# A change to a kernel

A Trainium2 kernel in raw Bass. Each change is traced through the code before it is run; then its result is given, and at the end why.

## The inputs

From the reference program:

~~~python
kernel_name = 'mk_rec_standalone_d1_rec_r8_527e33'
~~~

The reference program's inputs, by name, type and shape:

~~~text
r_uid: int32 [512]
r_mid: int32 [512]
r_cat: int32 [512]
r_historical_mid: int32 [512, 200]
r_historical_cat: int32 [512, 200]
r_mask: int32 [512, 200]
L0_rec_user_table: float32 [12500, 64]
L0_rec_mat_table: float32 [125000, 64]
L0_rec_cat_table: float32 [1000, 64]
L0_rec_lau_w1: float32 [512, 256]
L0_rec_lau_b1: float32 [256]
L0_rec_lau_w2: float32 [256, 128]
L0_rec_lau_b2: float32 [128]
L0_rec_lau_w3: float32 [128, 1]
L0_rec_lau_b3: float32 [1]
L0_rec_bn0_g: float32 [448]
L0_rec_bn0_b: float32 [448]
L0_rec_mlp_w1: float32 [448, 512]
L0_rec_mlp_b1: float32 [512]
L0_rec_bn1_g: float32 [512]
L0_rec_bn1_b: float32 [512]
L0_rec_mlp_w2: float32 [512, 256]
L0_rec_mlp_b2: float32 [256]
L0_rec_bn2_g: float32 [256]
L0_rec_bn2_b: float32 [256]
L0_rec_mlp_w3: float32 [256, 2]
L0_rec_mlp_b3: float32 [2]
~~~

## The kernel

This version passes the check below. Parts that the changes do not touch are left out, as marked.

~~~python
from collections import namedtuple
from contextlib import ExitStack
import concourse.bass as bass
from concourse import mybir
F32 = mybir.dt.float32
I32 = mybir.dt.int32
BF16 = mybir.dt.bfloat16
F16 = mybir.dt.float16
ALU = mybir.AluOpType
ACT = mybir.ActivationFunctionType
AX = mybir.AxisListType
P = 128
B, T, E = 512, 200, 64
D = 2 * E
C = B // P
H1, H2 = 256, 128
M1 = H1 // P
G = 4
S = B // (4 * G)
# ... lines 20 to 27 left out
GROUPS = (slice(0, 1), slice(1, C))
SPAN = (8, 24)
SINCE = (0, 8)
# ... lines 31 to 38 left out
Plan = namedtuple("Plan", "units halves tiles by_product late windows peel ring pairs")
def firsts(widths):
    return [[(sum(widths[b][g] for b in range(a)), widths[a][g]) for g in range(G)] for a in range(4)]
SORTED = Plan(units=S, halves=1, tiles=(range(0, 4), range(4, 7), range(7, 10), range(10, 13)),
              by_product=(2, 2, 2, 2), late=(1, 1, 2, 2), windows=firsts(WIDTHS), peel=S, ring=4, pairs=2)
GENERAL = Plan(units=2 * S, halves=2, tiles=tuple(range(4 * a, 4 * a + 4) for a in range(4)),
# ... lines 45 to 49 left out
for plan in (SORTED, GENERAL):
# ... lines 51 to 53 left out
class At:
    def __init__(self, plan, base, j):
        self.plan, self.base, self.j = plan, base, j
# ... lines 57 to 60 left out
        self.turn = base * (BODY // 4 // plan.ring) + unit // plan.ring
        self.load_turn = base * (BODY // 4 // LOADS) + unit // LOADS
        self.half = unit % plan.halves
        self.column = base * (BODY // 4 // plan.halves) + unit // plan.halves
        self.within = not isinstance(self.q, int) or 0 <= self.q < 4 * plan.units
    def ago(self, lag):
        return At(self.plan, self.base, self.j - lag)
    def products(self):
        late = self.plan.late is not None and self.n >= LATE
        return (self.plan.late if late else self.plan.by_product)[self.a]
    def made(self):
        stop = sum(self.plan.by_product[:self.a + 1])
        return slice(W * (stop - self.products()), W * stop)
    def arrived(self):
        tiles = 2 * len(self.plan.tiles[self.a])
        if self.plan.late is None:
            return (self.turn + 1) * 16 * (tiles - self.products())
        turns = [At(self.plan, 0, j) for j in range(4 * self.slot + self.a, self.j + 1, 4 * self.plan.ring)]
        return sum(16 * (tiles - t.products()) for t in turns)
    def row(self, g):
        a = self.a if self.plan.halves == 1 else 2 * self.half + self.a // 2
        return P * a + W * g + self.column
def rec_kernel(nc, r_uid, r_mid, r_cat, r_historical_mid, r_historical_cat, r_mask, user_table,
# ... lines 84 to 92 left out
    with ctx:
        ctx.enter_context(nc.allow_non_contiguous_dma(reason="small vectors of parameters"))
        def sb(name, shape, dt=F32):
            return ctx.enter_context(nc.sbuf_tensor(name, shape, dt))
        def bank(name):
            return ctx.enter_context(nc.psum_tensor(name, [P, 512], F32))
        def sem(name):
            return ctx.enter_context(nc.semaphore(name))
# ... lines 101 to 118 left out
        bn1 = sb("bn1", [P, 2, 4])
        bn2 = sb("bn2", [P, 2, 2])
        mw1 = sb("mw1", [P, 4, F1])
        mb1 = sb("mb1", [P, 4])
# ... lines 123 to 131 left out
        turn_of = sb("turn_of", [P, 2, S])
# ... lines 133 to 146 left out
        part = tok_int
# ... lines 148 to 154 left out
        in_turn = sb("in_turn", [P, C, S])
        perm = sb("perm", [P, C, B])
# ... lines 157 to 159 left out
        perm_t = sb("perm_t", [P, 4, B], BF16)
# ... lines 161 to 163 left out
        count_level = sb("count_level", [P, 2 * S])
        own_tok = sb("own_tok", [P, C, D])
        user_tok = sb("user_tok", [P, C, E])
        cur_t = sb("cur_t", [P, B])
        user_t = sb("user_t", [P, B])
        z1_bias = sb("z1_bias", [P, M1, B])
        idx_ring = sb("idx_ring", [P, RINGS, 2, TILES], I32)
        hist_all = sb("hist", [P, SORTED.ring * SORTED.tiles[3].stop * D])
# ... lines 172 to 186 left out
        pooled_t = sb("pooled_t", [P, 2, B])
        spent_t1 = t1[:, :, :, :].rearrange("p k m b -> p (k m b)")
        rank_of = spent_t1[:, 0:2 * B].rearrange("p (k b) -> p k b", k=2)
        key_diag = spent_t1[:, 2 * B:3 * B].rearrange("p (c q) -> p c q", c=C)
        in_class = spent_t1[:, 3 * B:4 * B].rearrange("p (c q) -> p c q", c=C)
# ... lines 192 to 194 left out
        ramp = pooled_t[:, 0, :]
        spent_w = w_row[:, :, :, :].rearrange("p k r n -> p (k r n)")
        edges = spent_w[0:1, 0:5 * G * (W + 8)].rearrange("p (k g x) -> p k g x", k=5, g=G)
        cat_rest = spent_w[0:KP, 0:2 * KC * E].rearrange("p (x k e) -> p x k e", x=2, e=E)
        w3_half = t2[:, 1, 0:P]
        cat_f = t2[0:KP, :, :].rearrange("p x n -> p (x n)")[:, 0:KC * E].rearrange("p (k e) -> p k e", e=E)
        x0 = sb("x0", [P, 4, B])
        tok_wrap = x0[:, :, :].rearrange("p k b -> p (k b)")[:, 0:2 * C * T].rearrange(
            "p (k c t) -> p k c t", k=2, c=C)
        y1 = hist_all[:, 0:4 * B].rearrange("p (m b) -> p m b", m=4)
        x1 = t1[:, :, :, :].rearrange("p k m b -> p (k m) b")
# ... lines 206 to 221 stand in the diff
        in_order = sb("in_order", [P, C, NOUT])
        cat_slots = nc.dram_tensor("cat_slots", [2, P, W * MADE], F16).ap()
        ps_hist = bank("ps_hist")
        ps_z1 = [[bank(f"ps_z1_{k}_{m}") for m in range(M1)] for k in range(2)]
        ps_base, ps_slots = ps_z1[1]
        ps_z2 = bank("ps_z2")
        ps_soft = bank("ps_soft")
        ps_pool = bank("ps_pool")
# ... lines 230 to 307 left out
        pooled_taken = sem("pooled_taken")
        own_steps = sem("own_steps")
        var_ready = sem("var_ready")
        std_ready = sem("std_ready")
        x0_ready = sem("x0_ready")
        x1_ready = sem("x1_ready")
        x2_ready = sem("x2_ready")
        mlp1_done = sem("mlp1_done")
        mlp2_done = sem("mlp2_done")
        mlp3_done = sem("mlp3_done")
        scale_ready = sem("scale_ready")
        result_ready = sem("result_ready")
        normed = sem("normed")
        ordered = sem("ordered")
        order_ready = sem("order_ready")
        stored = sem("stored")
        block = ctx.enter_context(nc.Block())
        LOADED_MLP = 16 * 15
        CONSTS = 6
        PACK, SPREAD = 19, (22, 20)
        def hist_ring(plan):
            size = plan.ring * plan.tiles[3].stop * D
            return hist_all[:, 0:size].rearrange("p (r u d) -> p r u d", r=plan.ring, d=D)
# ... lines 331 to 333 left out
        def walk(eng, plan, tick, then=None):
            quarters = 4 * plan.units
            peel = 4 * plan.peel
            for t in range(peel):
                tick(At(plan, 0, t))
                if then is not None:
# ... lines 340 to 346 left out
        def wait(eng, semaphore, count):
            if not isinstance(count, int) or count > 0:
                eng.wait_ge(semaphore, count)
        def counting(eng, semaphore):
            count = 0
            def chain(ins, more=False):
                nonlocal count
                count += 1
                ins.then_inc(semaphore, 1)
                if not more:
                    eng.wait_ge(semaphore, count)
            return chain
        def spread_loop(sp, plan):
            made = W * sum(plan.by_product)
            def load(t):
                wait(sp, one_hot_ready, 4 * (t.n - LOADS + 1))
                if plan.halves == 1:
                    turn = 1 if t.n >= SINCE[1] else 0
                else:
                    turn = t.half
                rows = cat_slots[turn].rearrange("(g s) x -> s g x", g=G)[bass.ds(t.column, 1), :, 0:made]
                sp.dma_start(cat_rows[:, t.load, :, 0:made], rows.broadcast_to([KP, G, made]))\
                  .then_inc(cats_loaded[t.load], 16)
            def store(turn):
                sp.wait_ge(small_ready, turn + 1)
                sp.dma_start(cat_slots[turn, :, 0:made], cat_small[:, turn, 0:made]).then_inc(cat_stored, 16)
                sp.wait_ge(cat_stored, 16 * (turn + 1))
            store(0)
            if plan.halves == 2:
                store(1)
            for n in range(min(plan.peel, plan.units)):
                load(At(plan, 0, 4 * n))
                if plan.halves == 1 and n == SINCE[1] - 2:
                    store(1)
            if plan.peel < plan.units:
                with sp.Fori(4 * plan.peel // BODY, 4 * plan.units // BODY) as i:
# ... lines 383 to 385 left out
        def _(sp):
            for k, src in enumerate((r_uid, r_mid, r_cat)):
                sp.dma_start(own_raw[:, k, :], src.rearrange("(p c) -> p c", c=C)).then_inc(loaded_own, 16)
            for k, src in enumerate((r_historical_mid, r_historical_cat)):
# ... lines 390 to 397 left out
            for k, src in enumerate((bn0_g, bn0_b)):
# ... lines 399 to 401 left out
            for k, (g1, g2) in enumerate(((bn1_g, bn2_g), (bn1_b, bn2_b))):
                sp.dma_start(bn1[:, k, :], g1.rearrange("(c p) -> p c", p=P)).then_inc(loaded_mlp, 16)
# ... lines 404 to 406 left out
            sp.dma_start(mb1[:, :], mlp_b1.rearrange("(m p) -> p m", p=P)).then_inc(loaded_mlp, 16)
# ... lines 408 to 424 left out
        def gather_loop(pool, plan):
            hist = hist_ring(plan)
            def unit(base, j):
# ... lines 428 to 431 left out
                for a in range(4):
                    count = At(plan, base, 4 * j + a).products()
                    for u in plan.tiles[a]:
                        gather(pool, hist[:, t.slot, u, 0:E], mat_table, idx_ring[:, t.slot, 0, u:u + 1],
                               gathered[t.slot][a])
                        if u >= plan.tiles[a].stop - count:
# ... lines 438 to 440 left out
            for n in range(min(plan.peel, plan.units)):
                unit(0, n)
            if plan.peel == plan.units:
                return
            with pool.Fori(1, 4 * plan.units // BODY) as i:
# ... lines 446 to 448 left out
        def _(pool):
# ... lines 450 to 454 left out
            pool.iota(later_key[:, :], [[-1, C]], base=B - 1, channel_multiplier=-C,
# ... lines 456 to 460 left out
            for a in range(4):
                for g in range(G):
                    first, width = SORTED.windows[a][g]
                    pool.memset(edges[:, 0, g, 2 * a:2 * a + 2], float(first))
# ... lines 465 to 473 left out
            for k in range(2):
                pool.iota(turn_of[:, k, :], [[1, S]], base=-SINCE[k] - SPAN[k], channel_multiplier=0,
# ... lines 476 to 478 left out
            for a in range(4):
# ... lines 480 to 487 left out
                for k in range(2):
                    columns = rank_of[:, k, a * P:(a + 1) * P].rearrange("p (g s) -> p g s", g=G)
                    last = pool.iota(columns[:, :, SINCE[k]:SINCE[k] + SPAN[k]], [[SPAN[k] * step, G], [1, SPAN[k]]],
# ... lines 491 to 501 left out
            pool.tensor_tensor(w_cur[:, :], w1_raw[:, 0, :], w1_raw[:, 2, :], ALU.add).then_inc(params_ready, 1)
            pool.tensor_tensor(w_base, w1_raw[:, 1, :], w1_raw[:, 2, :], ALU.subtract).then_inc(params_ready, 1)
# ... lines 504 to 508 left out
        def mlp1(pe, m, chunks):
            for k in chunks:
                size = CHUNKS[k][1]
                last = pe.matmul(ps_z1[m // 2][m % 2][:, :], mw1[0:size, k, m * P:(m + 1) * P],
                                 x0[0:size, k, :], start=(k == 0), stop=(k == 3))
            return last
        def hold(pe, bank, count):
            for _ in range(count):
                pe.matmul(bank[:, :], perm_t[:, 0, 0:P], perm_t[:, 0, :], start=True, stop=True)
        def spread(pe, bank_of, kind, rows, window_of):
            for a in range(4):
                for g in range(G):
                    first, width, column = window_of(a, g)
                    if column is None:
                        continue
                    for c in range(rows.start, rows.stop):
                        last = pe.matmul(bank_of[W * g:W * (g + 1), first:first + width],
# ... lines 526 to 530 left out
        def tensor_loop(pe, plan):
            quarters = 4 * plan.units
            last_tile = plan.tiles[3].stop
            hist, hist_t = hist_ring(plan), hist_pair(plan)
            def tick(t):
                z = t.ago(2)
                if z.within:
                    wait(pe, hist_taken, z.q + 1)
                    wait(pe, w_row_ready, z.q + 1)
                    for m in range(M1):
                        wait(pe, t1_ready, M1 * (z.q - 1) + m + 1)
                        at = 0
                        for g in range(G):
                            first, width = plan.windows[z.a][g]
                            last = pe.matmul(ps_z1[0][m][:, at:at + width], w_row[:, z.two, g, m * P:(m + 1) * P],
                                             hist_t[:, z.pair, g, first:first + width], start=True, stop=True)
# ... lines 547 to 549 left out
                if z.within:
# ... lines 551 to 554 left out
                    for g in range(G):
                        first, width = plan.windows[z.a][g]
                        last = pe.matmul(ps_soft[W * g:W * (g + 1), first:first + width],
                                         w3_alt[:, :, :].rearrange("p i x -> p (i x)"),
                                         t2[:, z.two, at:at + width], start=True, stop=True)
                        at += width
# ... lines 561 to 569 stand in the diff
                    wait(pe, cats_taken, z.q + 1)
                    for k, u in enumerate(plan.tiles[z.a]):
                        last = pe.transpose(ps_hist[:, k * P:(k + 1) * P], hist[:, z.slot, u, :], ident[:, :])
                    last.then_inc(hist_flipped, 1)
                z = t.ago(8)
                if z.a == 0 and z.within:
                    wait(pe, pooled_taken, z.n)
# ... lines 577 to 585 left out
                if z.within:
# ... lines 587 to 589 left out
                    for m in range(M1):
                        last = pe.matmul(ps_z2[:, 0:total], w2_sb[:, m, :], t1[:, z.two, m, 0:total],
# ... lines 592 to 597 left out
                if t.within:
                    wait(pe, one_hot_ready, t.q + 1)
                    wait(pe, hist_taken, t.q)
                    for u in range(t.products()):
                        for chunk in range(KC):
                            last = pe.matmul(ps_hist[:, u * 3 * E:(u + 1) * 3 * E],
# ... lines 604 to 607 left out
                if isinstance(t.q, int) and t.q == quarters + 2:
                    pe.wait_ge(x0_ready, 2)
                    pe.wait_ge(t1_ready, M1 * quarters)
                    pe.wait_ge(loaded_mlp, LOADED_MLP)
                    pe.wait_ge(w_row_ready, quarters)
# ... lines 613 to 622 stand in the diff
                    spread(pe, ps_slots, 1, GROUPS[1], sorted_window)
                if plan.halves == 1 and t == SPREAD[0]:
                    pe.wait_ge(slots_turned, 3)
                    pe.wait_ge(small_ready, 2)
                    spread(pe, ps_slots, 0, GROUPS[1], sorted_window)
            walk(pe, plan, tick, then)
        def flip_own(pe):
# ... lines 630 to 633 left out
            for c in range(C):
                last = pe.matmul(ps_hist[:, :], own_tok[:, c, :], perm[:, c, :], start=(c == 0), stop=(c == C - 1))
# ... lines 636 to 639 left out
            for m in range(M1):
                last = pe.matmul(ps_z1[1][m][:, :], w_cur[:, m * P:(m + 1) * P], cur_t[:, :], start=True, stop=True)
# ... lines 642 to 648 left out
        def _(pe):
            pe.wait_ge(consts_ready, CONSTS)
            pe.wait_ge(tables_ready, 1)
            for k in range(5):
                last = pe.matmul(ps_hist[:, k:k + 1], edges[:, k, :, :].rearrange("a g x -> a (g x)")[:, 0:P],
# ... lines 654 to 660 left out
            for m in range(M1):
                pe.matmul(ps_z2[:, 0:1], w2_sb[:, m, :], ones[:, 0:1], start=(m == 0), stop=(m == M1 - 1))
            pe.matmul(ps_z2[:, 1:2], w3_half, ones[:, 0:1], start=True, stop=True).then_inc(sums_done, 1)
            pe.wait_ge(members_ready, 2)
            for c in range(C):
                last = pe.matmul(ps_pool[:, 0:S], in_class[:, c, :], in_turn[:, c, :],
# ... lines 667 to 672 left out
            for a in range(4):
                for c in range(C):
                    last = pe.transpose(ps_z1[a // 2][a % 2][:, c * P:(c + 1) * P], perm[:, c, a * P:(a + 1) * P],
# ... lines 676 to 678 left out
            with pe.If(pe.value_load(most[0:1, 0:1], min_val=0, max_val=T + P) > P):
# ... lines 680 to 682 left out
                for h in range(2):
                    for kind in (1, 0):
                        spread(pe, ps_z1[h][kind], kind, slice(0, C), lambda a, g: (
                            SLOTS * (a - 2 * h), SLOTS, P * a + W * g if a // 2 == h else None))
                pe.wait_ge(members_ready, 4)
                for h in range(2):
                    for c in range(C):
                        last = pe.matmul(ps_soft[:, h * S:(h + 1) * S], in_class[:, c, :] if h == 0 else
# ... lines 691 to 699 left out
            with pe.Else():
                pe.wait_ge(perm_taken, 4)
                pe.wait_ge(biases_ready, 3)
                hold(pe, ps_z2, 8)
                pe.wait_ge(tok_ready, 1)
                for kind in (1, 0):
                    spread(pe, ps_z1[0][kind], kind, GROUPS[0], sorted_window)
# ... lines 707 to 713 left out
                tensor_loop(pe, SORTED)
            pe.wait_ge(x0_ready, 3)
            mlp1(pe, 0, (2,))
            pe.wait_ge(x0_ready, 4)
# ... lines 718 to 724 stand in the diff
                                 start=(k == 0), stop=(k == 3))
            for k, m in ((0, 0), (1, 0), (0, 1), (1, 1), (2, 0)):
                mlp2(k, m)
# ... lines 728 to 741 stand in the diff
                    last = pe.matmul(ps_order[:, c * 3 * NOUT:(c + 1) * 3 * NOUT], perm_t[:, a, c * P:(c + 1) * P],
                                     result_parts[:, a, :, :].rearrange("p x n -> p (x n)"),
                                     start=(a == 0), stop=(a == 3))
            last.then_inc(ordered, 1)
        def std(act, first, count, turn):
            cols = slice(first, first + count)
            act.wait_ge(var_ready, turn)
            act.activation(bn_std[:, cols], bn_mv[:, cols, 1], ACT.Sqrt, bias=eps_col[:, :]).then_inc(std_ready, 1)
        def take_own(act):
            act.wait_ge(own_flipped, 1)
            act.activation(cur_t[:, :], ps_hist[:, :], ACT.Copy).then_inc(cur_ready, 1)
            for m in range(M1):
                act.wait_ge(shared_done, 1 + m)
                act.activation(z1_bias[:, m, :], ps_z1[1][m][:, :], ACT.Identity, scale=0.5,
                               bias=b1_half[:, m:m + 1]).then_inc(setup_done, 1)
# ... lines 757 to 760 left out
        def take_cats(act, plan, turn, bank):
            for a in range(4):
                made, stop = At(plan, 0, a).made(), W * plan.tiles[a].stop
                last = act.activation(cat_small[:, turn, made], bank[:, stop - (made.stop - made.start):stop], ACT.Copy)
            last.then_inc(small_ready, 1)
        def scalar_loop(act, plan):
            per_unit = plan.tiles[3].stop
            hist_t = hist_pair(plan)
            def copy_idx(t):
                wait(act, pooled, t.n - plan.ring + 1)
                if plan.halves == 1:
                    turn = 1 if not isinstance(t.n, int) or t.n >= SINCE[1] else 0
                else:
                    turn = t.half
                act.activation(idx_ring[:, t.slot, :, 0:per_unit],
                               turned[:, :, turn, bass.ds(t.column, per_unit, W)],
                               ACT.Copy).then_inc(idx_copied, 1)
            def tick(t):
                if isinstance(t.q, int) and t.q == 5:
                    std(act, 0, 2, 1)
                z = t.ago(2)
                if z.within:
                    wait(act, z2_done, z.q - 1)
                    for m in range(M1):
                        wait(act, z1_done, M1 * z.q + m + 1)
                        if plan.halves == 2:
                            act.nop(nofuse=True)
                        at = 0
                        for g in range(G):
                            width = plan.windows[z.a][g][1]
                            last = act.activation(t1[:, z.two, m, at:at + width], ps_z1[0][m][:, at:at + width],
                                                  ACT.Tanh, scale=0.5,
                                                  bias=z1_bias[:, m, bass.ds(z.row(g), 1)])
# ... lines 794 to 796 left out
                if z.within:
# ... lines 798 to 800 left out
                    act.activation(hist_t[:, z.pair, :, W * tiles.start:W * tiles.stop].rearrange(
                        "p g (u c) -> p u g c", c=W),
                        ps_hist[:, 0:P * len(tiles)].rearrange("p (u g c) -> p u g c", g=G, c=W),
                        ACT.Copy).then_inc(hist_taken, 1)
                z = t.ago(3)
                if z.within:
# ... lines 807 to 809 left out
                    act.activation(t2[:, z.two, 0:total], ps_z2[:, 0:total], ACT.Tanh, bias=z2_bias[:, :],
                                   scale=0.25).then_inc(t2_ready, 1)
                z = t.ago(7)
                if z.a == 0 and z.within:
                    wait(act, neg_scores_ready, z.n + 1)
                    wait(act, weights_ready, z.n)
                    act.activation(exps[:, 0:per_unit * W], neg_scores[:, 0:per_unit * W], ACT.Exp, scale=-1.0,
                                   bias=neg_max[:, :], accum_out=exp_sum[:, :]).then_inc(exps_ready, 1)
# ... lines 818 to 825 left out
            if plan.halves == 1:
                act.wait_ge(slots_spread, 1)
                take_cats(act, plan, 0, ps_z1[0][1])
                act.wait_ge(slots_turned, 2)
            else:
                take_own(act)
                for h in range(2):
                    act.wait_ge(slots_spread, 2 * h + 1)
                    take_cats(act, plan, h, ps_z1[h][1])
# ... lines 835 to 837 left out
            if plan.halves == 1:
                take_own(act)
            if plan.halves == 2:
                act.wait_ge(counted, 2)
                act.activation(count_level[:, :].rearrange("p (s h) -> p h s", h=2),
                               ps_soft[:, 0:2 * S].rearrange("p (h s) -> p h s", h=2),
                               ACT.Copy, scale=BIG).then_inc(levels_ready, 1)
            def then(t):
                if plan.halves == 1 and t == SPREAD[1] + 1:
                    act.wait_ge(slots_spread, 3)
                    take_cats(act, plan, 1, ps_slots)
                if plan.halves == 1 and t == SPREAD[0] + 1:
# ... lines 850 to 852 left out
        def _(act):
            act.dma_start(tok_raw[:, 2, :, :], r_mask.rearrange("(p c) t -> p c t", c=C)).then_inc(loaded_mask, 16)
            act.wait_ge(edges_turned, 1)
            act.activation(edge_col[:, :], ps_hist[:, 0:5], ACT.Copy).then_inc(edges_ready, 1)
# ... lines 857 to 862 left out
            for c in range(C):
                act.activation(key_diag[:, c, :], ident[:, :], ACT.Copy, scale=sort_key[:, c:c + 1])                   .then_inc(diag_ready, 1)
            act.wait_ge(keys_spread, 1)
            for c in range(C):
                others = ps_soft[:, 0:P] if c == 0 else ps_soft[:, P:B]
                if c > 0:
                    act.wait_ge(ahead_ready, c)
                act.activation(signs[:, 0:P if c == 0 else B - P], others, ACT.Sign, scale=-1.0,
                               bias=sort_key[:, c:c + 1], accum_out=ahead[:, c:c + 1]).then_inc(ahead_ready, 1)
            act.wait_ge(loaded_lau, 96)
            act.activation(w3_col[:, :], w3_sb[:, :], ACT.Copy, scale=0.5).then_inc(halved, 1)
            act.activation(b1_half[:, :], b1_col[:, :], ACT.Copy, scale=0.5).then_inc(halved, 1)
            act.activation(b2_half[:, :], b2_col[:, :], ACT.Copy, scale=0.5).then_inc(halved, 1)
            act.wait_ge(halved, 3)
            act.activation(w3_half, ones[:, :], ACT.Copy, scale=w3_col[:, :]).then_inc(halved, 1)
            act.wait_ge(cleared, 2)
            act.activation(w3_alt[:, :, 0], ones[:, 0:W // 2], ACT.Copy, scale=w3_col[:, :]).then_inc(biases_ready, 1)
            act.wait_ge(sums_done, 1)
            act.activation(z2_bias[:, :], ps_z2[:, 0:1], ACT.Identity, scale=0.25,
                           bias=b2_half[:, :]).then_inc(biases_ready, 1)
            act.activation(score_bias[:, :], ps_z2[:, 1:2], ACT.Identity, bias=b3_all[:, :]).then_inc(biases_ready, 1)
            act.wait_ge(rank_ready, 2)
            act.wait_ge(tables_ready, 3)
            for c in range(1, C):
                if c > 1:
                    act.wait_ge(perm_rest, c - 1)
                act.activation(apart[:, :], rank_of[:, 1, :], ACT.Abs, scale=-1.0,
                               bias=rank[:, c:c + 1]).then_inc(abs_ready, 1)
                act.wait_ge(abs_ready, c)
                act.activation(perm[:, c, :], apart[:, :], ACT.Relu, scale=-1.0,
                               bias=ones[:, 0:1]).then_inc(perm_rest, 1)
            act.wait_ge(counted, 1)
            act.wait_ge(excess_ready, 1)
            act.activation(count_level[:, 0:S], ps_pool[:, 0:S], ACT.Copy, scale=BIG).then_inc(levels_ready, 1)
            for a in range(4):
                act.wait_ge(perm_turned, a + 1)
                act.activation(perm_t[:, a, :], ps_z1[a // 2][a % 2][:, :], ACT.Copy).then_inc(perm_taken, 1)
            act.wait_ge(biases_ready, 3)
            act.wait_ge(most_ready, 1)
            with act.If(act.value_load(most[0:1, 0:1], min_val=0, max_val=T + P) > P):
# ... lines 903 to 921 stand in the diff
                    dve.wait_ge(done, turn + k + 1)
                chain(dve.bn_stats(bn_raw[:, first + k, :], x), k < len(sources) - 1)
            for k in range(len(sources)):
                last = dve.bn_aggr(bn_mv[:, first + k, :], bn_raw[:, first + k, :])
            last.then_inc(var_ready, 1)
            dve.wait_ge(var_ready, MOMENTS.index(first) + 1)
        def gains(dve, chain, first, count, affine, own, bias=None):
            cols, these = slice(first, first + count), slice(own, own + count)
# ... lines 930 to 957 stand in the diff
        assert len(HALF_SHIFTS) == PACK < SPREAD[1] < SPREAD[0] - 1 < 4 * (SINCE[1] - SORTED.ring) + 6
        def prepare(dve, chain, tok_group):
            group = GROUPS[tok_group]
            for k, size in enumerate((NM, NC)):
                chain(dve.tensor_scalar(tok_wrap[:, k, group, :], tok_raw[:, k, group, :], 0, size,
                                        ALU.is_lt, ALU.mult), True)
                chain(dve.tensor_scalar(tok_int[:, k, group, :], tok_raw[:, k, group, :], -size, size - 1,
                                        ALU.max, ALU.min), True)
            for c in range(group.start, group.stop):
                chain(dve.tensor_tensor_scan(gap[:, c, :], ones_t[:, :], mask_f[:, c, :], 0.0,
                                             ALU.add, ALU.subtract), c < group.stop - 1)
        def start_group(dve, chain, tok_group):
            group = GROUPS[tok_group]
            for k in range(2):
                chain(dve.tensor_tensor(tok_int[:, k, group, :], tok_int[:, k, group, :],
                                        tok_wrap[:, k, group, :], ALU.add), True)
            chain(dve.tensor_tensor(shift[:, 0, group, :], gap[:, group, :], mask_f[:, group, :], ALU.mult))
# ... lines 975 to 977 left out
        def shift_group(dve, chain, tok_group, bit, halves=range(2)):
            group = GROUPS[tok_group]
            at = (slice(None), group)
            by, old, new = 1 << bit, bit % 2, 1 - bit % 2
            if 0 in halves:
# ... lines 983 to 985 left out
            if 1 in halves and bit < BITS - 1:
                chain(dve.scalar_tensor_tensor(out=shift[:, new, group, :], in0=moving[at], scalar=0,
                                               in1=shift[:, old, group, :], op0=ALU.is_equal, op1=ALU.mult))
                chain(dve.copy_predicated(shift[:, new, group, 0:T - by], moving[:, group, by:T],
                                          shift[:, old, group, by:T]))
        def end_group(dve, chain, tok_group):
            group = GROUPS[tok_group]
            chain(dve.tensor_single_scalar(part[:, 0, group, :], key[:, group, :], CAT_BITS,
                                           ALU.logical_shift_right), True)
            chain(dve.tensor_single_scalar(part[:, 1, group, :], key[:, group, :], (1 << CAT_BITS) - 1,
                                           ALU.bitwise_and))
            for k in range(2):
                last = dve.tensor_copy(tok[:, k, group, 0:T], part[:, k, group, :])
            last.then_inc(tok_ready, 1)
        def level_slots(dve, chain, column):
            chain(dve.tensor_scalar(neg_scores[:, :], ramp[:, :], edge_col[:, column:column + 1], 0.5,
                                    ALU.subtract, ALU.add))
            chain(dve.tensor_scalar(exps[:, :], neg_scores[:, :], 0.0, NEVER, ALU.is_lt, ALU.mult))
            chain(dve.scalar_tensor_tensor(out=slot_level[:, :], in0=neg_scores[:, :], scalar=-BIG,
                                           in1=exps[:, :], op0=ALU.mult, op1=ALU.add))
        def turn_slots(dve, turn, kind, bank, width):
            dve.wait_ge(slots_spread, 2 * turn + 2 - kind)
            if kind == 1:
                dve.wait_ge(small_ready, turn + 1)
            dve.transpose(turned[:, kind, turn, 0:width], bank[:, 0:width]).then_inc(slots_turned, 1)
        def vector_loop(dve, plan):
            units = plan.units
            width = W * plan.tiles[3].stop
            hist = hist_ring(plan)
            own_chain = counting(dve, own_steps)
            def tick(t):
                z = t.ago(1)
                if z.within:
                    count, last = z.products(), plan.tiles[z.a].stop
                    wait(dve, cats_done, z.q + 1)
                    wait(dve, pooled, z.n - plan.ring + 1)
                    dve.tensor_reduce(hist[:, z.slot, last - count:last, E:D],
                                      ps_hist[:, 0:count * 3 * E].rearrange("p (u a e) -> p u e a", a=3, e=E),
                                      AX.X, ALU.add).then_inc(cats_taken, 1)
                z = t.ago(8)
                if z.a == 0 and z.within:
                    wait(dve, exps_ready, z.n + 1)
                    wait(dve, pooled, z.n)
                    dve.tensor_scalar(safe_sum[:, :], exp_sum[:, :], edge_col[:, 2 + plan.halves:3 + plan.halves], None,
                                      ALU.add).then_inc(safe_sum_ready, 1)
# ... lines 1031 to 1035 left out
                    dve.tensor_scalar(exps[:, 0:width], exps[:, 0:width], inv_sum[:, :], None,
                                      ALU.mult).then_inc(exps_scaled, 1)
# ... lines 1038 to 1040 left out
                if t.within:
                    count = t.products()
# ... lines 1043 to 1045 left out
                    for chunk in range(KC):
                        last = dve.tensor_scalar(one_hot[:, t.two, chunk, 0:count * P].rearrange(
                            "p (k g c) -> p k g c", g=G, c=W), cats,
                                                 cat_id[0:KP, chunk:chunk + 1], None, ALU.is_equal)
                    last.then_inc(one_hot_ready, 1)
                if isinstance(t.q, int) and t.q == 4:
                    dve.wait_ge(user_ready, 1)
                    moments(dve, own_chain, 0, [user_t[:, :], cur_t[:, :]])
# ... lines 1054 to 1059 stand in the diff
                                      count_level[:, bass.ds(z.n, 1)], score_bias[:, :],
                                      ALU.add, ALU.min).then_inc(mask_term_ready, 1)
                    wait(dve, scores_done, 4 * (z.n + 1))
                    wait(dve, exps_ready, z.n)
                    wait(dve, mask_term_ready, z.n + 1)
                    dve.nop(nofuse=True)
                    dve.tensor_tensor_reduce(out=neg_scores[:, 0:width], in0=ps_soft[:, 0:width],
                                             in1=mask_term[:, 0:width], scale=-1.0, scalar=CLAMP,
                                             op0=ALU.add, op1=ALU.min,
                                             accum_out=neg_max[:, :]).then_inc(neg_scores_ready, 1)
                z = t.ago(1)
                if z.within:
# ... lines 1072 to 1074 left out
                    for g in range(G):
                        last = dve.scalar_tensor_tensor(out=w_row[:, z.two, g, :], in0=w_prod,
                                                        scalar=cur_t[:, bass.ds(z.row(g), 1)],
                                                        in1=ps_base[:, 0:H1], op0=ALU.mult, op1=ALU.add)
                    last.then_inc(w_row_ready, 1)
                z = t.ago(9)
                if z.a == 0 and z.within:
                    wait(dve, rows_flipped, z.n + 1)
                    rows = 4 // plan.halves
                    to = pooled_t[:, :, :].rearrange("p k (a g s) -> p k a g s", a=4, g=G)
                    to = to[:, :, rows * z.half:rows * (z.half + 1), :, bass.ds(z.column, 1)]
# ... lines 1086 to 1088 left out
                    last.then_inc(pooled_taken, 1)
            group_chain = counting(dve, group_steps)
            def then(t):
                if t == 0:
                    dve.wait_ge(cur_ready, 1)
                    dve.wait_ge(setup_done, M1)
                    dve.tensor_copy(ps_base[:, 0:H1], w_base).then_inc(base_ready, 1)
                    dve.wait_ge(tables_ready, 4)
                    dve.wait_ge(edges_ready, 1)
                    dve.wait_ge(base_ready, 1)
                    level_slots(dve, group_chain, 0 if plan.halves == 1 else 2)
                if plan.halves == 2:
                    return
                if t == 1:
                    prepare(dve, group_chain, 1)
                if t == 2:
                    start_group(dve, group_chain, 1)
                if t < PACK:
                    for half in HALF_SHIFTS[t]:
                        shift_group(dve, group_chain, 1, half // 2, (half % 2,))
                if t == PACK:
                    end_group(dve, group_chain, 1)
# ... lines 1111 to 1113 left out
            if plan.halves == 2:
                group_chain(dve.memset(tok[:, :, :, T:], 0.0), True)
                prepare(dve, group_chain, 1)
                start_group(dve, group_chain, 1)
                for half in range(2 * BITS):
                    shift_group(dve, group_chain, 1, half // 2, (half % 2,))
                end_group(dve, group_chain, 1)
                dve.wait_ge(counted, 1)
                dve.wait_ge(keys_spread, 1)
                for h, to in enumerate((in_class, key_diag)):
# ... lines 1124 to 1127 left out
                for h in range(2):
                    for kind in (1, 0):
                        turn_slots(dve, h, kind, ps_z1[h][kind], width)
                dve.wait_ge(levels_ready, 2)
            else:
                for kind in (1, 0):
                    turn_slots(dve, 0, kind, ps_z1[0][kind], width)
            dve.wait_ge(loaded_cat, 16)
            own_chain(dve.tensor_copy(cat_part[:, :, 0, :], cat_f))
            own_chain(dve.tensor_tensor(cat_rest[:, 0, :, :], cat_f, cat_part[:, :, 0, :], ALU.subtract))
            own_chain(dve.tensor_copy(cat_part[:, :, 1, :], cat_rest[:, 0, :, :]))
            own_chain(dve.tensor_tensor(cat_rest[:, 1, :, :], cat_rest[:, 0, :, :], cat_part[:, :, 1, :], ALU.subtract))
            own_chain(dve.tensor_copy(cat_part[:, :, 2, :], cat_rest[:, 1, :, :]))
            dve.sem_inc(parts_ready, 1)
            dve.wait_ge(params_ready, 2)
            dve.wait_ge(biases_ready, 3)
# ... lines 1144 to 1149 stand in the diff
            chain(dve.memset(user_t[E:P, :], 0.0), True)
            chain(dve.memset(bn0[E:P, :, 0:1], 0.0), True)
            chain(dve.memset(turned[:, :, :, SORTED.tiles[3].stop * W:], 0.0), True)
            dve.memset(rank_of[:, :, :], -1.0).then_inc(cleared, 1)
            dve.memset(w3_alt[:, :, :], 0.0).then_inc(cleared, 1)
            dve.wait_ge(loaded_own, 48)
            for k, size in enumerate((NU, NM, NC)):
                chain(dve.tensor_scalar(own_wrap[:, k, :], own_raw[:, k, :], 0, size, ALU.is_lt, ALU.mult), k < 2)
            chain(dve.tensor_tensor(own_sum[:, :, :], own_wrap[:, :, :], own_raw[:, :, :], ALU.add))
            for k, size in enumerate((NU, NM, NC)):
# ... lines 1160 to 1166 left out
            dve.scalar_tensor_tensor(out=sort_key[:, :], in0=counts[:, :], scalar=float(B), in1=later_key[:, :],
                                     op0=ALU.mult, op1=ALU.add).then_inc(sort_key_ready, 1)
# ... lines 1169 to 1173 left out
            for k, group in enumerate(GROUPS):
                rows = P * (group.stop - group.start)
                dve.tensor_scalar(rank[:, group], ahead[:, group], -0.5, (rows - 1) / 2,
                                  ALU.mult, ALU.add).then_inc(rank_ready, 1)
# ... lines 1178 to 1180 left out
            chain(dve.tensor_reduce(row_class[:, :], reached[:, :, :], AX.X, ALU.add))
            for k, group in enumerate(GROUPS):
                chain(dve.scalar_tensor_tensor(out=row_turn[:, group], in0=row_class[:, group], scalar=-float(SPAN[k]),
                                               in1=rank[:, group], op0=ALU.mult, op1=ALU.add), k == 0)
# ... lines 1185 to 1188 left out
            for c in range(C):
                last = dve.tensor_scalar(in_turn[:, c, :], turn_of[:, min(c, 1), :], row_turn[:, c:c + 1],
                                         counts[:, c:c + 1], ALU.is_equal, ALU.mult)
# ... lines 1192 to 1197 left out
            chain(dve.tensor_reduce(fullest[:, :], ps_pool[:, 0:S], AX.X, ALU.max))
            dve.tensor_scalar(excess[:, :], fullest[:, :], edge_col[:, 1:2], 0.0,
                              ALU.subtract, ALU.max).then_inc(excess_ready, 1)
# ... lines 1201 to 1206 left out
                shift_group(dve, chain, 0, bit)
            end_group(dve, chain, 0)
            chain(dve.tensor_reduce(stack[:, :], ident[:, :].rearrange("p (g i) -> p i g", i=W), AX.X, ALU.add), True)
            with dve.If(dve.value_load(most[0:1, 0:1], min_val=0, max_val=T + P) > P):
# ... lines 1211 to 1230 stand in the diff
            dve.wait_ge(normed, 5)
            leaky(x2[:, 0, :], y2[:, 0, :]).then_inc(x2_ready, 1)
            gains(dve, chain, 9, 1, bn2, 1, mb2)
            dve.wait_ge(normed, 6)
            leaky(x2[:, 1, :], y2[:, 1, :]).then_inc(x2_ready, 1)
            dve.wait_ge(mlp3_done, 1)
            chain(dve.tensor_tensor(half_out[:, :, :], ps_out[0][:, 0:4 * NOUT].rearrange("p (a n) -> p a n", a=4),
                                    mb3[:, :].rearrange("p (a n) -> p a n", a=1).broadcast_to([P, 4, NOUT]), ALU.add))
            dve.wait_ge(mlp3_done, 2)
            chain(dve.tensor_tensor(result[:, :, :], half_out[:, :, :],
                                    ps_out[1][:, 0:4 * NOUT].rearrange("p (c n) -> p c n", c=4), ALU.add))
            parts = [result_parts[:, :, x, :] for x in range(3)]
            chain(dve.tensor_copy(parts[0], result[:, :, :]))
            chain(dve.tensor_tensor(result_rest[:, :, :], result[:, :, :], parts[0], ALU.subtract))
            chain(dve.tensor_copy(parts[1], result_rest[:, :, :]))
            dve.tensor_tensor(parts[2], result_rest[:, :, :], parts[1], ALU.subtract).then_inc(result_ready, 1)
            dve.wait_ge(ordered, 1)
            dve.tensor_reduce(in_order[:, :, :], ps_order[:, 0:C * 3 * NOUT].rearrange(
                "p (c x n) -> p c n x", c=C, x=3), AX.X, ALU.add).then_inc(order_ready, 1)
# ... lines 1250 to 1252 left out
def kernel(**inputs):
# ... lines 1254 to 1262 left out
    out = nc.dram_tensor("out", (B, NOUT), F32, kind="ExternalOutput").ap()
# ... lines 1264 to 1266 left out
~~~

## The check

Each version is built for the chip and then run in the instruction-level simulator with its race detector on. The run must end, and the outputs must be finite and agree with the reference within bounds. A version can fail by a data race, a semaphore race, a deadlock, NaN or inf, wrong values, a read of memory that it has not written, or a refusal by the build. The simulator fills memory that was never written with NaN and refuses most reads of bytes that still belong to an earlier tile.

## Change 1, to the kernel above

~~~diff
--- before.py
+++ after.py
@@ -206,16 +206,16 @@
         y2 = hist_all[:, 4 * B:6 * B].rearrange("p (m b) -> p m b", m=2)
         x2 = t2
         bn_raw = sb("bn_raw", [P, 10, 6])
+        bn_pooled = sb("bn_pooled", [P, 2, 12])
         bn_mv = sb("bn_mv", [P, 10, 2])
         eps_col = sb("eps_col", [P, 1])
         bn_mean = sb("bn_mean", [P, 10])
         bn_gm = sb("bn_gm", [P, 10])
-        bn_gb = sb("bn_gb", [P, 10])
+        bn_over = sb("bn_over", [P, 10])
         bn_inv = sb("bn_inv", [P, 10])
         bn_off = sb("bn_off", [P, 10])
         bn_std = sb("bn_std", [P, 10])
         bn_scale = sb("bn_scale", [P, 10])
-        bn_shift = sb("bn_shift", [P, 10])
         half_out, result, result_rest = [spent_w[:, k * 4 * NOUT:(k + 1) * 4 * NOUT].rearrange(
             "p (a n) -> p a n", a=4) for k in range(3)]
         result_parts = sb("result_parts", [P, 4, 3, NOUT], BF16)
@@ -561,9 +561,9 @@
                     last.then_inc(scores_done, 1)
                 if isinstance(t.q, int) and t.q == quarters + 3:
                     mlp1(pe, 0, (1,))
-                    mlp1(pe, 1, (0,))
+                    mlp1(pe, 1, (0, 1))
                     pe.wait_ge(hist_taken, quarters)
-                    hold(pe, ps_hist, 5)
+                    hold(pe, ps_hist, 3)
                 z = t.ago(1)
                 if z.within:
                     wait(pe, gathered[z.slot][z.a], z.arrived())
@@ -613,10 +613,8 @@
                     pe.wait_ge(slots_turned, 4)
                     mlp1(pe, 0, (0,))
                 if isinstance(t.q, int) and t.q == quarters + LAG - 1:
-                    mlp1(pe, 1, (1,))
                     mlp1(pe, 2, (0, 1))
                     mlp1(pe, 3, (0, 1))
-                    hold(pe, ps_hist, 6)
             def then(t):
                 if plan.halves == 1 and t == SPREAD[1]:
                     pe.wait_ge(tok_ready, 2)
@@ -718,7 +716,6 @@
             mlp1(pe, 0, (3,)).then_inc(mlp1_done, 1)
             for m in range(1, 4):
                 mlp1(pe, m, range(2, 4)).then_inc(mlp1_done, 1)
-            hold(pe, ps_hist, 7)
             def mlp2(k, m):
                 pe.wait_ge(x1_ready, k + 1)
                 return pe.matmul((ps_z2, ps_hist)[m][:, :], mw2[:, k, m * P:(m + 1) * P], x1[:, k, :],
@@ -728,14 +725,14 @@
             mlp2(3, 0).then_inc(mlp2_done, 1)
             mlp2(2, 1)
             mlp2(3, 1).then_inc(mlp2_done, 1)
-            hold(pe, ps_z1[0][0], 8)
+            hold(pe, ps_z1[0][0], 3)
             for k in range(2):
                 pe.wait_ge(x2_ready, k + 1)
                 for a in range(4):
                     last = pe.matmul(ps_out[k][:, a * NOUT:(a + 1) * NOUT], x2[:, k, a * P:(a + 1) * P], mw3[:, k, :],
                                      start=True, stop=True)
                 last.then_inc(mlp3_done, 1)
-                hold(pe, ps_z1[0][0], (8, 3)[k])
+                hold(pe, ps_z1[0][0], (4, 3)[k])
             pe.wait_ge(result_ready, 1)
             for c in range(C):
                 for a in range(4):
@@ -903,19 +900,17 @@
                 scalar_loop(act, GENERAL)
             with act.Else():
                 scalar_loop(act, SORTED)
-            def scaled(turn, first, outs, banks):
-                act.wait_ge(scale_ready, turn)
-                for k, (y, ps) in enumerate(zip(outs, banks)):
-                    act.activation(y, ps[:, :], ACT.Identity, scale=bn_scale[:, first + k:first + k + 1],
-                                   bias=bn_off[:, first + k:first + k + 1]).then_inc(normed, 1)
+            def scaled(k, y, bank):
+                act.wait_ge(scale_ready, k + 1)
+                act.activation(y, bank[:, :], ACT.Identity, scale=bn_scale[:, 4 + k:5 + k],
+                               bias=bn_off[:, 4 + k:5 + k]).then_inc(normed, 1)
             std(act, 2, 2, 2)
-            for half in range(2):
-                ms = (2 * half, 2 * half + 1)
-                std(act, 4 + ms[0], 2, 3 + half)
-                scaled(1 + half, 4 + ms[0], [y1[:, m, :] for m in ms], [ps_z1[half][m % 2] for m in ms])
+            for m in range(4):
+                std(act, 4 + m, 1, 3 + m)
+                scaled(m, y1[:, m, :], ps_z1[m // 2][m % 2])
             for m in range(2):
-                std(act, 8 + m, 1, 5 + m)
-                scaled(3 + m, 8 + m, [y2[:, m, :]], [(ps_z2, ps_hist)[m]])
+                std(act, 8 + m, 1, 7 + m)
+                scaled(4 + m, y2[:, m, :], (ps_z2, ps_hist)[m])
         def moments(dve, chain, first, sources, done=None, turn=0):
             for k, x in enumerate(sources):
                 if done is not None:
@@ -930,28 +925,32 @@
             gamma, mean = affine[:, 0, these], bn_mv[:, cols, 0]
             if bias is not None:
                 chain(dve.tensor_tensor(bn_mean[:, cols], mean, bias[:, these], ALU.add))
-                mean = bn_mean[:, cols]
-                chain(dve.tensor_tensor(bn_gb[:, cols], gamma, bias[:, these], ALU.mult), True)
+                chain(dve.tensor_tensor(bn_over[:, cols], bias[:, these], bn_mean[:, cols], ALU.subtract))
+                mean = bn_over[:, cols]
             chain(dve.tensor_tensor(bn_gm[:, cols], gamma, mean, ALU.mult), True)
             dve.wait_ge(std_ready, MOMENTS.index(first) + 1)
             chain(dve.reciprocal(bn_inv[:, cols], bn_std[:, cols]))
             for k in range(count):
                 col = slice(first + k, first + k + 1)
-                chain(dve.scalar_tensor_tensor(out=bn_shift[:, col], in0=bn_gm[:, col], scalar=bn_inv[:, col],
-                                               in1=affine[:, 1, own + k:own + k + 1],
-                                               op0=ALU.mult, op1=ALU.subtract), True)
-            chain(dve.tensor_tensor(bn_scale[:, cols], gamma, bn_inv[:, cols], ALU.mult))
-            if bias is not None:
-                for k in range(count):
-                    col = slice(first + k, first + k + 1)
-                    last = dve.scalar_tensor_tensor(out=bn_off[:, col], in0=bn_gb[:, col], scalar=bn_inv[:, col],
-                                                    in1=bn_shift[:, col], op0=ALU.mult, op1=ALU.subtract)
+                last = dve.scalar_tensor_tensor(out=bn_off[:, col], in0=bn_gm[:, col], scalar=bn_inv[:, col],
+                                                in1=affine[:, 1, own + k:own + k + 1],
+                                                op0=ALU.mult, op1=ALU.subtract if bias is None else ALU.add)
+                chain(last, True)
+            last = dve.tensor_tensor(bn_scale[:, cols], gamma, bn_inv[:, cols], ALU.mult)
+            if bias is None:
+                chain(last)
+            else:
                 last.then_inc(scale_ready, 1)
-        MOMENTS = (0, 2, 4, 6, 8, 9)
+        MOMENTS = (0, 2, 4, 5, 6, 7, 8, 9)
+        def pooled_moments(dve, chain, part):
+            turns = (slice(0, S - 1), slice(S - 1, S))[part]
+            for k in range(2):
+                columns = pooled_t[:, k, :].rearrange("p (r s) -> p r s", s=S)[:, :, turns]
+                chain(dve.bn_stats(bn_pooled[:, k, 6 * part:6 * part + 6], columns), k == 0 or part == 0)
         def norm_inputs(dve, chain, first, sources):
             gains(dve, chain, first, 2, bn0, first)
             for k, x in enumerate(sources, first):
-                dve.tensor_scalar(x0[:, k, :], x, bn_scale[:, k:k + 1], bn_shift[:, k:k + 1],
+                dve.tensor_scalar(x0[:, k, :], x, bn_scale[:, k:k + 1], bn_off[:, k:k + 1],
                                   ALU.mult, ALU.subtract).then_inc(x0_ready, 1)
         BITS = (T - 1).bit_length()
         HALF_SHIFTS = [range(0)] * 3 + [range(half, half + 1) for half in range(2 * BITS)]
@@ -1054,6 +1053,9 @@
                 if isinstance(t.q, int) and t.q == 6:
                     dve.wait_ge(loaded_mlp, LOADED_MLP)
                     norm_inputs(dve, own_chain, 0, [user_t[:, :], cur_t[:, :]])
+                if plan.halves == 1 and t.q == 4 * units + 2:
+                    dve.wait_ge(pooled_taken, units - 1)
+                    pooled_moments(dve, own_chain, 0)
                 z = t.ago(7)
                 if z.a == 0 and z.within:
                     dve.tensor_scalar(mask_term[:, 0:width], slot_level[:, 0:width],
@@ -1144,6 +1146,10 @@
             dve.wait_ge(levels_ready, 1)
             walk(dve, plan, tick, then)
             dve.wait_ge(pooled_taken, units)
+            if plan.halves == 2:
+                pooled_moments(dve, own_chain, 0)
+            pooled_moments(dve, own_chain, 1)
+            dve.wait_ge(pooled_taken, units)
         @block.vector
         def _(dve):
             chain = counting(dve, vec)
@@ -1211,20 +1217,22 @@
                 vector_loop(dve, GENERAL)
             with dve.Else():
                 vector_loop(dve, SORTED)
-            moments(dve, chain, 2, [pooled_t[:, 0, :], pooled_t[:, 1, :]])
+            for k in range(2):
+                last = dve.bn_aggr(bn_mv[:, 2 + k, :], bn_pooled[:, k, :])
+            last.then_inc(var_ready, 1)
+            dve.wait_ge(var_ready, 2)
             norm_inputs(dve, chain, 2, [pooled_t[:, 0, :], pooled_t[:, 1, :]])
             def leaky(out_, in_):
                 return dve.scalar_tensor_tensor(out=out_, in0=in_, scalar=0.1, in1=in_, op0=ALU.mult, op1=ALU.max)
             ps_y1 = [ps_z1[m // 2][m % 2][:, :] for m in range(4)]
-            moments(dve, chain, 4, ps_y1[0:2], mlp1_done, 0)
-            gains(dve, chain, 4, 2, bn1, 0, mb1)
-            moments(dve, chain, 6, ps_y1[2:4], mlp1_done, 2)
-            dve.wait_ge(normed, 1)
-            leaky(x1[:, 0, :], y1[:, 0, :]).then_inc(x1_ready, 1)
-            gains(dve, chain, 6, 2, bn1, 2, mb1)
-            for m in range(1, 4):
-                dve.wait_ge(normed, m + 1)
-                leaky(x1[:, m, :], y1[:, m, :]).then_inc(x1_ready, 1)
+            for m in range(4):
+                moments(dve, chain, 4 + m, [ps_y1[m]], mlp1_done, m)
+                if m > 0:
+                    dve.wait_ge(normed, m)
+                    leaky(x1[:, m - 1, :], y1[:, m - 1, :]).then_inc(x1_ready, 1)
+                gains(dve, chain, 4 + m, 1, bn1, m, mb1)
+            dve.wait_ge(normed, 4)
+            leaky(x1[:, 3, :], y1[:, 3, :]).then_inc(x1_ready, 1)
             moments(dve, chain, 8, [ps_z2[:, :]], mlp2_done, 0)
             gains(dve, chain, 8, 1, bn2, 0, mb2)
             moments(dve, chain, 9, [ps_hist[:, :]], mlp2_done, 1)
~~~

### Trace

1. Hunks, in order.
 - Buffers: adds `bn_pooled` [P,2,12]; `bn_gb` becomes `bn_over`; `bn_shift` goes.
 - PE at `quarters + 3`: `mlp1(pe, 1, (0, 1))`, hold on `ps_hist` 5 to 3.
 - PE at `quarters + LAG - 1`: m=1 chunk 1 and a hold of 6 go.
 - PE tail: hold of 7 on `ps_hist` goes; holds on `ps_z1[0][0]` shrink to 3, 4 and 3.
 - ACT: four single-column `std`/`scaled` turns for layer 1, two for layer 2; `var_ready`, `std_ready` and `scale_ready` renumbered.
 - `gains`: new formula and new increment site; `MOMENTS` has eight entries; `pooled_moments` is new; `norm_inputs` reads `bn_off`.
 - `vector_loop`: early statistics at `t.q == 4 * units + 2`, the remainder after the walk.
 - DVE tail: `bn_aggr` from `bn_pooled`, then a per-m loop.

2. Buffers. The new tensor is 2*12*4 = 96 bytes per partition, and one [P,10] tensor of 40 bytes goes. Growth is 56 bytes. The total cannot be formed from the printed lines. No printed line still uses `bn_gb` or `bn_shift`.

3. PE, m=1 chunk 1 moved earlier. Is `x0[:, 1, :]` ready? `pe.wait_ge(x0_ready, 2)` stands at `quarters + 2`, and the tick `quarters + 3` already ran `mlp1(pe, 0, (1,))` on that chunk. Bank `ps_z1[0][1]` gets start at k=0, then k=1, then k=2 and 3 at the tail through `range(2, 4)`. Each chunk appears once. For m=2 and 3: (0, 1), then 2 and 3. For m=0: (0), (1), (2), (3). All four sums are complete, and no group shares a bank with another.

4. Removed holds. Each hold writes junk with start=True and is read by nobody. Did one provide ordering? No semaphore hangs on them. `ps_hist` is next written by `mlp2(0, 1)`, start at k=0, after `pe.wait_ge(hist_taken, quarters)` has covered the ACT read. The DVE reads of product results in that bank are behind `cats_taken`, which PE waits for before each transpose.

5. The hold on `ps_z1[0][0]` after `mlp2(3, 1)`: have its readers finished? DVE statistics on bank 0 precede `scale_ready` 1, the ACT read of the bank precedes `normed` 1, and `x1_ready` 1 comes after that. PE has waited for `x1_ready` 4. The overwrite is ordered.

6. `var_ready` by hand. `moments(0)` gives 1, pooled 2, m=0..3 give 3, 4, 5, 6, then 7 and 8. ACT waits: `std(0,2,1)`, `std(2,2,2)`, `std(4+m,1,3+m)` = 3..6, `std(8+m,1,7+m)` = 7, 8. `MOMENTS.index(first) + 1`: 0→1, 2→2, 4→3, 5→4, 6→5, 7→6, 8→7, 9→8. These match both for `var_ready` and for `std_ready`.

7. `scale_ready` and `normed`. `gains` with a bias adds one each for 4, 5, 6, 7, 8, 9: totals 1..6. `scaled(k)` waits k+1, k=0..5. Column `4 + k` is 4..9, as written. `normed` totals 1..6; DVE waits 1, 2, 3, 4, then 5, 6.

8. Can the tail cycle?
 - Trip m=0: DVE waits `mlp1_done` 1, gives `var_ready` 3, waits `std_ready` 3. ACT gives it, then waits `scale_ready` 1, which DVE gives.
 - Trip m=1: `mlp1_done` 2, `var_ready` 4, then `normed` 1. ACT's `scaled(0)` needs only `scale_ready` 1. Then `std_ready` 4.
 - Trip m=3: `var_ready` 6, `normed` 3, x1[2], `std_ready` 6, `scale_ready` 4; then `normed` 4 and x1[3]. `mlp2_done` 1 needs `x1_ready` 4. PE's four `mlp1_done` increments depend only on `x0_ready`. No cycle results.

9. Bank collisions: in trip m, ACT may read bank m-1 in `scaled(m-1)` while DVE reads bank m in `bn_stats`. `ps_z1[m // 2][m % 2]` gives four separate banks. In layer 2, ACT reads `ps_z2` while DVE reads `ps_hist`; also separate. PE fills bank m+1 while DVE reads m.

10. Aliases: `y1` lies in `hist_all`, and `x1` in `t1`. The first `y1` write follows `mlp1_done` 1, which follows `x0_ready` 4 and thus the pooling matmuls. The first `x1` write follows it too, with all of PE's `t1` matmuls earlier on its in-order matmul queue.

11. `gains` arithmetic with a bias: `bn_mean` = mean+b, `bn_over` = b-(mean+b), `bn_gm` = gamma times that, offset = gm*inv + beta. ACT gives scale*ps + offset, the intended normalisation of ps+b. Without bias: gm*inv - beta, and `norm_inputs` subtracts it. Both signs agree.

12. `gains` hazards. `bn_mean` and `bn_over` each wait in `chain`. `bn_gm` passes True, but the reciprocal's chain waits for a count that includes it. The offset write uses `chain(last, True)` and `scale_ready` is attached to the later `bn_scale` write. Does `scale_ready` cover `bn_off`? The Trainium skill's TensorE page calls the VectorE queue strict FIFO, and its VectorE page says the next op does not start until the pipe empties, so the earlier write is finished when the later one completes. The old count=2 offset loop already put its increment on the last of two writes. In the no-bias case `chain(last)` waits for all of them.

13. `pooled_moments` shapes. S = 512/16 = 32. The view is [P,16,32]; part 0 takes 16*31 = 496 elements, part 1 takes 16*1 = 16. Their sum is 512. Output slices are 0:6 and 6:12, so `bn_aggr` sees all 12 values of each k, every one written. Each half-count is 248 or 8 if even and odd elements are split in stream order, so none would be empty. Both operands are SBUF fp32. The Trainium skill does not say how `bn_stats` treats a pattern with two free dimensions; that remains a risk.

14. Is the early read's data present? In SORTED the column index is the unit, and unit n is written at q = 4n+9: unit 0 at 9, unit 15 at 69, unit 30 at 129, unit 31 at 133. The statistics run at q = 130 after `dve.wait_ge(pooled_taken, units - 1)` = 31, so units 0..30 are complete. Can unit 31 meet that wait instead? It is issued later by the same engine. Its write touches s=31 only, disjoint from `slice(0, S - 1)`. The wait cannot stall for ever, since its 31 increments were issued by q=129.

15. Is q=130 reached with an integer q? SORTED peels all its units, and the walk has to reach 133 for the last store. The epilogue lines are left out, but PE's own tests at `quarters + 3` use the same counting. GENERAL short-circuits on `plan.halves` and runs part 0 after `pooled_taken` reaches units.

16. Part 1: the walk ends, `wait_ge(pooled_taken, units)`, then two `bn_stats`. For part 1, k=1 the `more` flag is False, so `own_chain` waits for every `own_steps` increment, part 0's included. `bn_aggr` outside the If therefore reads finished bytes. Its increment rides on the second `bn_aggr`, and DVE waits `var_ready` 2 before `norm_inputs`.

17. Weighing. The counters agree, the arithmetic holds and no cycle appears. The riskiest new access is the strided read of `pooled_t` at q=130 while unit 31 is still to be written; `dve.wait_ge(pooled_taken, units - 1)` and the disjoint slice close it. The residual doubt is the unseen behaviour of `bn_stats` on the two-dimensional pattern and of `bn_aggr` on unequal counts. The forecast is a pass.

Verdict before the run: it passes the check (chance of passing: 82 in 100).

### Result

The version passed the check.

## Why change 1 passed

A near version read memory that it had not written, or went out of bounds:

~~~text
RuntimeError: Attempt to read data for sbuf tensor bn_pooled (id: 92) accessed memory that's partially uninitialized
~~~

From that version to this one (the hunks that bear on the fault; 6 others are left out):

~~~diff
--- before.py
+++ after.py
@@ -1054,4 +1054,7 @@
                     dve.wait_ge(loaded_mlp, LOADED_MLP)
                     norm_inputs(dve, own_chain, 0, [user_t[:, :], cur_t[:, :]])
+                if plan.halves == 1 and t.q == 4 * units + 2:
+                    dve.wait_ge(pooled_taken, units - 1)
+                    pooled_moments(dve, own_chain, 0)
                 z = t.ago(7)
                 if z.a == 0 and z.within:
@@ -1099,7 +1102,4 @@
                 if plan.halves == 2:
                     return
-                if t == 4 * units + 2:
-                    dve.wait_ge(pooled_taken, units - 1)
-                    pooled_moments(dve, group_chain, 0)
                 if t == 1:
                     prepare(dve, group_chain, 1)
~~~

The fragile place is where the first `bn_stats` pair is issued. `walk` calls `then(t)` inside `for t in range(peel)`, with `peel = 4 * plan.peel`; SORTED has `peel=S`, so `t` runs 0 to 127.

The near version tested `if t == 4 * units + 2:` (130) inside `then`. That test was never true, so `bn_pooled[:, k, 0:6]` was never written. Part 1 after the walk wrote only 6:12. `bn_aggr` then read all 12 values per k, which fits "bn_pooled" being "partially uninitialized"; that this read raised it is likely, since the message names no instruction.

This version puts the call in `tick` under `plan.halves == 1 and t.q == 4 * units + 2`. Ticks must continue to 133, because unit 31's columns are stored at `t.ago(9)`, so 130 is met.

At 130, `dve.wait_ge(pooled_taken, units - 1)` covers units 0 to 30. Part 0 reads `slice(0, S - 1)`, which excludes unit 31's column. Part 1 runs after `pooled_taken` reaches 32. The deciding rule comes from the code: `then` stops at the peel, while `tick` drains the lag. The message confirms that every half must be written before aggregation.

The trace in hindsight. The forecast was right. Steps 14 and 15 decided it: unit 30 at q = 129, statistics at 130, unit 31 at 133, each agreeing on recount. Step 15 rested partly on the left-out end of `walk`, but the store of unit 31 requires tick 133.

Step 12 is false where it says "does not start until the pipe empties, so the earlier write is finished": the VectorE page calls that gap not a data-visibility fence, and says an instruction that is not held starts earlier. Its strict FIFO remark, and the simulator's pass, are what remain; chip behaviour was not run.

Step 1 is false where it says the holds on `ps_z1[0][0]` "shrink to 3, 4 and 3": the first two shrink from 8 to 3 and from 8 to 4, and the third was 3 before and stays 3. Nothing in the forecast rests on it.

The result settles step 17's doubt about the two-dimensional `bn_stats` pattern and unequal counts, in the simulator only.

To carry over. When a statistic is split into an early part inside a software-pipelined walk and a late part after it, check which callback reaches the trigger tick: a tick past the peel exists for the draining function, not for one called only over the peel.
